# A change to a kernel

A Trainium2 kernel in raw Bass. Each change is traced through the code before it is run; then its result is given, and at the end why.

## The inputs

From the reference program:

~~~python
kernel_name = 'mk_flamingo_gated_d2_seqx_r8_11a623'
~~~

The reference program's inputs, by name, type and shape:

~~~text
x: float32 [16, 128, 128]
ctx_1024: float32 [16, 128, 128]
g_xattn: float32 [2]
g_ffn: float32 [2]
L0_xattn_Wq: float32 [128, 128]
L0_xattn_bq: float32 [128]
L0_xattn_Wk: float32 [128, 128]
L0_xattn_bk: float32 [128]
L0_xattn_Wv: float32 [128, 128]
L0_xattn_bv: float32 [128]
L0_xattn_Wo: float32 [128, 128]
L0_xattn_bo: float32 [128]
L0_ffn_router_w: float32 [128, 8]
L0_ffn_router_b: float32 [8]
L0_ffn_w1: float32 [8, 128, 1024]
L0_ffn_w2: float32 [8, 512, 128]
L1_xattn_w_q: float32 [128, 128]
L1_xattn_w_k: float32 [128, 128]
L1_xattn_w_v: float32 [128, 128]
L1_xattn_w_o: float32 [128, 128]
L1_ffn_W1: float32 [8, 128, 512]
L1_ffn_b1: float32 [8, 512]
L1_ffn_W2: float32 [8, 512, 128]
L1_ffn_b2: float32 [8, 128]
~~~

## The kernel

This version passes the check below. Parts that the changes do not touch are left out, as marked.

~~~python
import numpy as np
import concourse.bass as bass
from concourse import mybir
from contextlib import ExitStack
class Chain:
    def __init__(self, eng, sem):
        self.eng, self.sem, self.k = eng, sem, 0
    def link(self, ins):
        ins.then_inc(self.sem, 1)
        self.k += 1
        self.eng.wait_ge(self.sem, self.k)
def wait(eng, sem, count):
    if count > 0:
        eng.wait_ge(sem, count)
FFN = (512, 512)
def build(nc, A, out):
    f32, bf16, i32 = mybir.dt.float32, mybir.dt.bfloat16, mybir.dt.int32
    ALU, ACT, AX = mybir.AluOpType, mybir.ActivationFunctionType, mybir.AxisListType.X
    ds = bass.ds
    NB, T, D = A["x"].shape
    H, HD = 16, 8
    NE = A["rw"].shape[1]
    F0, F1 = FFN
    C0, C1 = F0 // T, F1 // T
    W0, W1 = 3 * F0, 2 * F1 + C1
    G, GB = 4, NB // 4
    GT = GB * T
    NTOK = NB * T
    KD = NTOK // T - 1
    K = NE + KD
    KP = K + 1
    TT = NTOK // T
    NI = 2 * TT + NE - 1
    NJ = NI + 1
    BLOCK = 8
    R = 4
    RW = 2 * R
    XR, AHEAD, FIRST = 8, 6, 4
    EPS = 1e-5
    GUESS, K1, K2 = 0x5F1FFFF9, 0.703952253, 2.38924456
    VSCALE = (0.375 * K1 ** 5) ** -2
# ... lines 42 to 47 stand in the diff
    WARM = (20, 22, 30, 10, 10, 14, 2, 3, 2, 4)
    ctx = ExitStack()
    def sb(name, shape, dt=f32):
        return ctx.enter_context(nc.sbuf_tensor(name, shape, dt))
    def sem(name):
        return ctx.enter_context(nc.semaphore(name))
    def bc(ap, at, n):
        shape = list(ap.shape)
        return ap.unsqueeze(at).broadcast_to(shape[:at] + [n] + shape[at:])
    def scratch(name, shape, dt=f32):
        return nc.dram_tensor(name, shape, dt, kind="Internal").ap()
    with ctx:
        band_d = scratch("band_d", (NB, 2 * T))
        kparts_d = scratch("kparts_d", (2 * PARTS - 1, HD * H, NTOK), bf16)
        qparts_d = scratch("qparts_d", (PARTS, HD * H, NTOK), bf16)
        rows_d = {k: scratch(f"rows_{k}_d", (NTOK, 2 * D)) for k in "bd"}
        back_d = scratch("back_d", (NTOK + K * T, D))
        b2pair_d = scratch("b2pair_d", (NE, D))
        bank = [ctx.enter_context(nc.psum_tensor(f"bank{i}", [128, 512], f32)) for i in range(4)]
        pairA = ctx.enter_context(nc.psum_tensor("pairA", [128, 2, 512], f32))
        pairB = ctx.enter_context(nc.psum_tensor("pairB", [128, 2, 512], f32))
# ... lines 69 to 81 stand in the diff
        iota_p = sb("iota_p", [128, T])
        iota_pb = sb("iota_pb", [128, T], bf16)
        place_b = sb("place_b", [128, NB], bf16)
        part = sb("part", [128, 1])
        spare = sb("spare", [128, KP])
        edge = sb("edge", [128, 2])
        two_of = sb("two_of", [128, 2])
        slot_of = sb("slot_of", [128, TT])
        gates = sb("gates", [128, 4])
        tg = sb("tg", [128, 4])
        half_gate = sb("half_gate", [128, 1])
        wq0, wk0, wv0, wo0 = (sb(n, [128, 128]) for n in ("wq0", "wk0", "wv0", "wo0"))
        wq1, wk1, wv1, wo1 = (sb(n, [128, 128]) for n in ("wq1", "wk1", "wv1", "wo1"))
        bqk = sb("bqk", [1, 2, 128])
        bo_row = sb("bo_row", [1, 128])
        bv_col = sb("bv_col", [128, 1])
        rw = sb("rw", [128, NE])
        rb = sb("rb", [128, NE])
        len_row = sb("len_row", [1, 128])
        b2a = sb("b2a", [NE, D])
        b2b = sb("b2b", [NE, D])
        x = sb("x", [128, NB, D])
        xn = sb("xn", [128, NB, D])
        ctx_s = sb("ctx_s", [128, NB, D])
        big = sb("big", [128, NB, 128])
        ctxT = sb("ctxT", [128, NTOK])
# ... lines 108 to 114 stand in the diff
        less_f = sb("less_f", [128, NE + 1])
# ... lines 116 to 123 stand in the diff
        anT = sb("anT", [128, T])
        identb = sb("identb", [128, 128], bf16)
        st = sb("st", [128, NB, 6])
        lnv = sb("lnv", [128, 8, NB])
        lni = sb("lni", [128, NB], i32)
        sums = sb("sums", [NB, 128])
        sumsT = sb("sumsT", [128, 2, NB])
        ks_sb = sb("ks_sb", [NB, 128])
        prod = sb("prod", [NB, 128])
        sm = sb("sm", [NB, 5, HD])
        band = sb("band", [NB, 2 * T])
        wvo = sb("wvo", [128, 128])
        bvo = sb("bvo", [128, 128])
        gt = sb("gt", [128, 2, 512])
        parts = sb("parts", [128, G, PARTS, GT], bf16)
        res = sb("res", [128, 2, GT])
        ohr = sb("ohr", [128, NB, NB])
        fill_b = sb("fill_b", [128, 512], bf16)
        logit = sb("logit", [128, NB, NE])
        lw = sb("lw", [128, 3, NB, NE])
        oh = sb("oh", [128, NB, NE])
        ohb = sb("ohb", [128, NB + 1, NE], bf16)
        r16 = sb("r16", [128, 8, NB])
        cnt = sb("cnt", [128, 3, NE])
# ... lines 148 to 155 left out
        mp3 = sb("mp3", [128, PARTS, NB], bf16)
        mprest = sb("mprest", [128, NB])
        ohm = ctx_s[:, :, :].rearrange("p b d -> p (b d)").bitcast(bf16)[:, 0:NB * 3 * KP].rearrange("p (b a k) -> p b a k", a=3, k=KP)
# ... lines 159 to 170 left out
        xs = qs[:, :, :, :].rearrange("p a h t -> p (a h t)").bitcast(f32).rearrange("p (r d) -> p r d", r=TT)
        wring = sb("wring", [128, RW, W0])
        b2r = sb("b2r", [128, R, D])
        xt = qs[:, 0, :, :].rearrange("p h t -> p (h t)").bitcast(f32).rearrange("p (r d) -> p r d", r=XR)
        xtT = sb("xtT", [128, 2, T])
        sil = prob[:, 0, :, :].rearrange("p (b c) t -> p b (c t)", b=2)
        act = prob[:, 1, :, :].rearrange("p (b c) t -> p b c t", b=2)
        ysb = sb("ysb", [128, R, D])
        S = {}
        def s(name):
            if name not in S:
                S[name] = sem("s_" + name)
            return S[name]
# ... lines 184 to 191 left out
        def stats(eng, b):
            return eng.bn_stats(st[:, b, :].rearrange("p a d -> p (a d)"), x[:, b, :].rearrange("p a d -> p (a d)"))
        def rstd(eng, c, nth, lo=0, hi=NB):
# ... lines 195 to 220 left out
        def normalise(nth, who, own=True):
            before_ = dict(xn_made)
            for queue, name, one in ((DV, "D", norm_dve), (AC, "A", norm_act), (PO, "P", norm_dve)):
# ... lines 224 to 239 left out
        def warm(eng, bank_, n):
            for _ in range(n):
                eng.matmul(bank_, onesb[:, :], fill_b[:, :], start=True, stop=True)
# ... lines 243 to 251 left out
            eng.dma_start(bo_row[:, :], A["bo"]).then_inc(s("w0"), 16)
            eng.dma_start(bv_col[:, :], A["bv"]).then_inc(s("w0"), 16)
            for n, t in (("wk1", wk1), ("wv1", wv1), ("wq1", wq1), ("wo1", wo1)):
                eng.dma_start(t[:, :], A[n]).then_inc(s("w1"), 16)
            eng.dma_start(rw[:, :], A["rw"]).then_inc(s("w1"), 16)
            eng.dma_start(rb[:, :], A["rb"].broadcast_to((128, NE))).then_inc(s("w1"), 16)
            eng.dma_start(b2a[:, :], A["b2"]).then_inc(s("w1"), 16)
            eng.dma_start(b2b[0:NE - 1, :], A["b2"][1:NE, :]).then_inc(s("w1"), 16)
            eng.dma_start(b2b[NE - 1:NE, :], A["b2"][0:1, :]).then_inc(s("w1"), 16)
        SP.append(loads_sp)
        def first_weights(wts, which):
            def sp(eng):
                for e in which:
                    eng.dma_start(wring[:, e, 0:wts.shape[2]], wts[e:e + 1].rearrange("a p w -> (a p) w")).then_inc(s(f"w_in{e}"), 16)
            SP.append(sp)
        first_weights(A["wts0"], range(3))
        def loads_act(eng):
            for g in range(G // 2, G):
                load_x(eng, g)
            eng.dma_start(gates[:, :], A["gates"].broadcast_to((128, 4))).then_inc(s("gates"), 16)
            for g in range(G):
                eng.dma_start(ctx_s[:, g * GB:(g + 1) * GB, :], A["ctx"][g * GB:(g + 1) * GB].rearrange("b t d -> t b d")).then_inc(s(f"ctx{g}"), 16)
            eng.wait_ge(s("gates"), 16)
            eng.activation(tg[:, :], gates[:, :], ACT.Tanh).then_inc(s("tg"), 1)
# ... lines 276 to 296 stand in the diff
            eng.iota(iota_p[:, :], pattern=[[1, T]], base=0, channel_multiplier=0, allow_small_or_imprecise_dtypes=True)
            eng.iota(iota_pb[:, :], pattern=[[1, T]], base=0, channel_multiplier=0, allow_small_or_imprecise_dtypes=True)
            eng.iota(part[:, :], pattern=[[0, 1]], base=0, channel_multiplier=1, allow_small_or_imprecise_dtypes=True)
            eng.iota(spare[:, :], pattern=[[T, KP]], base=NTOK, channel_multiplier=1, allow_small_or_imprecise_dtypes=True)
            eng.iota(edge[:, :], pattern=[[T, 2]], base=0, channel_multiplier=T, allow_small_or_imprecise_dtypes=True)
            eng.iota(two_of[:, :], pattern=[[2, 2]], base=0, channel_multiplier=2, allow_small_or_imprecise_dtypes=True)
            eng.iota(slot_of[:, :], pattern=[[T, TT]], base=0, channel_multiplier=1, allow_small_or_imprecise_dtypes=True)
            eng.memset(ohb[:, :, :], 0.0)
            eng.memset(pre[:, :, :], 0.0)
            eng.memset(band[:, :], 0.0).then_inc(s("c0"), 1)
            eng.wait_ge(s("c0"), 3)
            eng.affine_select(out=two_of[:, 1:2], in_=two_of[:, 1:2], compare_op=ALU.not_equal, fill=1000.0,
# ... lines 309 to 330 stand in the diff
        def a_stats(eng):
            c = chain(eng, "dve")
            for b in range(NB):
                if b % GB == 0:
                    eng.wait_ge(s(f"x_in{b // GB}"), 16)
                i = stats(eng, slice(b, b + 1))
            c.link(i)
# ... lines 338 to 344 stand in the diff
            for g in range(G):
                eng.wait_ge(s("ctxT"), g + 1)
                i = eng.reduce_sum(sumsT[:, 1, g * GB:(g + 1) * GB], ctxT[:, g * GT:(g + 1) * GT].rearrange("p (b t) -> p b t", t=T), AX)
# ... lines 348 to 356 stand in the diff
                    eng.wait_ge(s("ctxT"), g - 1)
                for j in range(GB):
                    i = eng.transpose(bank[g % 2][:, j * T:(j + 1) * T], ctx_s[:, g * GB + j, :], ident[:, :])
                i.then_inc(s("ctxTp"), 1)
            eng.wait_ge(s("ohr"), 1)
            for b in range(NB):
                eng.matmul(bank[4][0:NB, 0:D], ohr[:, b, :], x[:, b, :], start=(b == 0), stop=False)
            i = eng.matmul(bank[4][0:NB, 0:D], NMR, onesf[:, :], start=False, stop=True)
            i.then_inc(s("xsum"), 1)
            eng.wait_ge(s("w0"), 16 * 8)
            eng.matmul(bank[3][:, 0:128], wv0[:, :], wo0[:, :], start=True, stop=True)
            eng.matmul(bank[3][:, 128:256], bv_col[:, 0:1].broadcast_to((128, 128)), wo0[:, :], start=True, stop=False)
            eng.matmul(bank[3][:, 128:256], onesf[0:1, :], bo_row[:, :], start=False, stop=True).then_inc(s("wvop"), 1)
            eng.wait_ge(s("sums"), 1)
            eng.transpose(bank[5][:, 0:NB], sums[:, :], ident[0:NB, 0:NB]).then_inc(s("sumsTp"), 1)
            eng.wait_ge(s("sumsT"), 1)
            eng.wait_ge(s("csum"), 1)
            for j, w in enumerate((wq0, wk0)):
                eng.matmul(bank[6 + j][0:NB, 0:128], sumsT[:, j, :], w[:, :], start=True, stop=False)
                i = eng.matmul(bank[6 + j][0:NB, 0:128], len_row[0:1, 0:NB], bqk[0:1, j, :], start=False, stop=True)
            i.then_inc(s("qksum"), 1)
            eng.wait_ge(s("ctxT"), G)
            eng.wait_ge(s("w1"), 16 * 9)
            eng.wait_ge(s("wvo"), 1)
            for g in range(G):
                i = eng.matmul(bank[g], wk1[:, :], ctxT[:, g * GT:(g + 1) * GT], start=True, stop=True)
# ... lines 383 to 385 left out
        def a_act(eng):
            for g in range(G):
                eng.wait_ge(s("ctxTp"), g + 1)
                eng.activation(ctxT[:, g * GT:(g + 1) * GT], bank[g % 2], ACT.Copy).then_inc(s("ctxT"), 1)
# ... lines 390 to 392 left out
            eng.wait_ge(s("tg"), 1)
            eng.wait_ge(s("w1"), 16 * 9)
            eng.activation(wvo[:, :], bank[3][:, 0:128], ACT.Copy, scale=tg[:, 0:1])
            eng.activation(bvo[:, :], bank[3][:, 128:256], ACT.Copy, scale=tg[:, 0:1]).then_inc(s("wvo"), 1)
            eng.wait_ge(s("sumsTp"), 1)
            eng.activation(sumsT[:, 0, :], bank[5][:, 0:NB], ACT.Copy).then_inc(s("sumsT"), 1)
            eng.activation(wo1[:, :], wo1[:, :], ACT.Copy, scale=tg[:, 1:2])
            for g in range(G):
                if g == 2:
                    eng.wait_ge(s("corr"), 1)
                    eng.activation(sm[:, 3, :], sm[:, 0, :], ACT.Exp, bias=sm[:, 2, 0:1], scale=1.0 / (H * T)).then_inc(s("corre"), 1)
# ... lines 404 to 406 left out
        def a_dve(eng):
# ... lines 408 to 411 left out
            c.link(eng.reduce_sum(sm[:, 0, :], prod[:, :].rearrange("p (h c) -> p c h", c=HD), AX))
            c.link(eng.reduce_max(sm[:, 1, 0:1], sm[:, 0, :], AX))
            eng.tensor_scalar(sm[:, 2, 0:1], sm[:, 1, 0:1], -1.0 / (H * T), None, ALU.mult).then_inc(s("corr"), 1)
# ... lines 415 to 417 left out
            eng.wait_ge(s("consts"), 1)
            eng.tensor_scalar(band[:, T - HD:T], sm[:, 3, :], sm[:, 4, 1:2], None, ALU.mult)
            eng.tensor_scalar(band[:, 2 * T - HD:2 * T - 1], sm[:, 3, 0:HD - 1], sm[:, 4, 1:2], None, ALU.mult).then_inc(s("band"), 1)
        DV.append(a_dve)
        def a_pool(eng):
            eng.wait_ge(s("wvo"), 1)
            eng.wait_ge(s("xsum"), 1)
            eng.tensor_tensor(x[:, :, :], x[:, :, :], bc(bvo[:, :], 1, NB), ALU.add).then_inc(s("xb"), 1)
# ... lines 426 to 453 left out
        def k_sp(eng):
            v = kparts_d.rearrange("i p t -> p i t")
            for g in range(G):
                eng.wait_ge(s("kp"), g + 1)
                mine = slice(g * GT, (g + 1) * GT)
                eng.dma_start(v[:, 0:PARTS, mine], parts[:, g, :, :]).then_inc(s("kparts_d"), 16)
                eng.dma_start(v[:, PARTS:, mine], parts[:, g, 0:PARTS - 1, :]).then_inc(s("kparts_d"), 16)
        def ctxmix_pe(eng):
# ... lines 462 to 468 left out
            for g in range(G):
# ... lines 470 to 472 left out
                for j in range(GB):
                    b = g * GB + j
                    i = eng.matmul(bank[4 + g % 2][:, j * T:(j + 1) * T], ctx_s[:, b, :], big[:, b, :], start=True, stop=True)
# ... lines 476 to 487 left out
        def ctxmix_dve(eng):
            eng.wait_ge(s("xb"), 1)
            for g in range(G):
# ... lines 491 to 494 left out
                for j in range(GB):
                    i = stats(eng, slice(g * GB + j, g * GB + j + 1))
# ... lines 497 to 507 left out
        def floor_div(eng, c, dst, tmp, src, n, more=0):
            c.link(eng.tensor_scalar(tmp, src, 1.0 / n, (more + 0.5) / n - 0.5, ALU.mult, ALU.add))
            nearest(eng, c, dst, tmp)
        def values():
            def v_pe(eng):
                for g in range(G):
# ... lines 514 to 516 left out
                    for j in range(GB):
                        i = eng.matmul(bank[g % 2][:, j * 128:(j + 1) * 128], ctxT[:, g * GT + j * T:g * GT + (j + 1) * T], wv1[:, :],
# ... lines 519 to 528 left out
        def row_out(eng, tag, g, half, src):
            v = rows_d[tag].rearrange("(b t) (w d) -> w t b d", t=T, w=2)[half]
# ... lines 531 to 556 left out
        def route_b(xn_ready):
            rank_pe(1)
            values()
            def dve(eng):
# ... lines 561 to 580 left out
                for half in (slice(0, NB // 2), slice(NB // 2, NB)):
                    eng.tensor_tensor(ohp[:, half, :], bc(iota_pb[:, :], 1, NB // 2), bc(place_b[:, half], 2, T), ALU.is_equal).then_inc(s("hot"), 1)
# ... lines 583 to 613 left out
        def route_d(xn_ready):
# ... lines 615 to 617 left out
            base, crossed, first, back = of_tile[:, 0:2], of_tile[:, 2:4], of_tile[:, 4:5], of_tile[:, 5:6]
            expert, wrap, away, low, gate = (job[:, k, :] for k in range(5))
            at_tile, at_back, segTp, of_job = bank[3][0:1, 0:NJ], bank[3][0:1, 64:64 + NJ], bank[3][0:TT, 128:128 + T], bank[3][:, 256:256 + NJ]
            def dve(eng):
# ... lines 622 to 633 left out
                for half in (slice(0, NB // 2), slice(NB // 2, NB)):
                    eng.tensor_tensor(ohp[:, half, :], bc(iota_pb[:, :], 1, NB // 2), bc(place_b[:, half], 2, T), ALU.is_equal).then_inc(s("hot"), 1)
# ... lines 636 to 648 left out
                c.link(eng.tensor_tensor(base, two_of[0:TT, :], crossed, ALU.add))
                eng.tensor_tensor(back, first, base[:, 0:1], ALU.subtract)
                c.link(eng.tensor_tensor(begun[:, 0:2, :], bc(iota_p[0:TT, 0:NJ], 1, 2), bc(base, 2, NJ), ALU.is_ge))
# ... lines 652 to 665 left out
                eng.tensor_scalar(low, away, -1.0, half_gate[:, 0:1], ALU.is_ge, ALU.mult)
# ... lines 667 to 673 left out
            def pe2(eng):
# ... lines 675 to 688 left out
                eng.transpose(segTp, seg[:, :], ident[:, :]).then_inc(s("job_sums"), 1)
# ... lines 690 to 708 left out
        def b_pe(eng):
# ... lines 710 to 715 left out
            for g in range(G):
# ... lines 717 to 719 left out
                for j in range(GB):
                    i = eng.transpose(bank[g % 2][:, j * T:(j + 1) * T], xn[:, g * GB + j, :], ident[:, :])
# ... lines 722 to 726 left out
        def b_act(eng):
# ... lines 728 to 733 left out
            eng.activation(lw[:, 1, :, :], lw[:, 0, :, :], ACT.Exp).then_inc(s("lexp"), 1)
        AC.append(b_act)
        def b_dve(eng):
# ... lines 737 to 741 left out
            eng.wait_ge(s("consts"), 1)
# ... lines 743 to 751 left out
            eng.tensor_scalar(maxp[:, :], r16[:, 5, :], tg[:, 2:3], None, ALU.mult).then_inc(s("maxp"), 1)
# ... lines 753 to 755 left out
        def experts_b(wts, meanwhile):
            n = {k: s(f"{k}_b") for k in ("xTp", "xT", "h", "half", "act", "yp", "y")}
# ... lines 758 to 777 left out
            def turn_over(eng, t):
                wait(eng, n["xT"], t.k)
                wait(eng, *row_in(t))
                eng.transpose(bank[0][:, 0:T], xt[:, t.x, 0:D], ident[:, :]).then_inc(n["xTp"], 1)
            def up(eng, t):
# ... lines 783 to 786 left out
                P = (pairA, pairB)[t.bank]
                for f in range(2 * C0):
                    g_, o = divmod(f, C0)
                    i = eng.matmul(P[:, g_, o * T:(o + 1) * T], wring[:, slot, f * 128:(f + 1) * 128], xtT[:, t.bank, :],
# ... lines 791 to 820 left out
            def act_step(eng, t):
                wait(eng, n["h"], t.k + 1)
                wait(eng, n["act"], t.k - 1)
                eng.activation(sil[:, t.bank, :], (pairA, pairB)[t.bank][:, 0, :], ACT.Silu).then_inc(n["half"], 1)
# ... lines 825 to 841 left out
            def dve_step(eng, t):
# ... lines 843 to 846 left out
                wait(eng, n["half"], t.k + 1)
                wait(eng, n["yp"], t.k - 1)
                eng.tensor_tensor(act[:, t.bank, :, :].rearrange("p c t -> p (c t)"), (pairA, pairB)[t.bank][:, 1, :], sil[:, t.bank, :], ALU.mult)\
# ... lines 850 to 865 left out
            def gate_parts(eng):
# ... lines 867 to 872 left out
                for i in range(PARTS):
# ... lines 874 to 896 left out
        def experts_d(wts, gate):
            n = {k: s(f"{k}_d") for k in ("xTp", "xT", "h", "half", "act", "yp", "y")}
# ... lines 899 to 926 left out
            def turn_over(eng, t):
                wait(eng, n["xT"], t - 1)
                wait(eng, *row_in(t))
                eng.transpose(bank[0][:, t % 2 * T:(t % 2 + 1) * T], xs[:, t, 0:D], ident[:, :]).then_inc(n["xTp"], 1)
            def up(eng, i, tau):
                wait(eng, n["xT"], min(i // 2 + 1, TT))
                wait(eng, n["act"], i - 1)
                wait(eng, n["half"], i - 1)
                wait(eng, *weights_in(i))
                P = (pairA, pairB)[i % 2]
                for f in range(C1):
                    g_, o = divmod(f, C1 // 2)
                    j = eng.matmul(P[:, g_, o * T:(o + 1) * T], wring[:, i % RW, f * 128:(f + 1) * 128],
                                   xT_all[:, ds(tau, 1), :].rearrange("p a t -> p (a t)"), start=True, stop=True)
                j.then_inc(n["h"], 1)
            def down(eng, i):
                wait(eng, n["act"], i + 1)
                wait(eng, n["half"], i + 1)
# ... lines 945 to 964 left out
            def relu_act(eng):
                for i in range(NI):
# ... lines 967 to 969 left out
                    for c_ in range(C1 // 2):
                        j = eng.activation(act[:, i % 2, c_, :], (pairA, pairB)[i % 2][:, 0, c_ * T:(c_ + 1) * T], ACT.Relu,
                                           bias=wring[:, i % RW, F1 + c_:F1 + c_ + 1])
                    j.then_inc(n["half"], 1)
            AC.append(relu_act)
            def relu_dve(eng, i):
# ... lines 976 to 978 left out
                for c_ in range(C1 // 2, C1):
                    o = c_ - C1 // 2
                    j = eng.tensor_scalar(act[:, i % 2, c_, :], (pairA, pairB)[i % 2][:, 1, o * T:(o + 1) * T],
# ... lines 982 to 1014 left out
                eng.indirect_dma_start(out=xs[:, t, :], out_offset=None, in_=rows_d["d"],
                                       in_offset=bass.IndirectOffsetOnAxis(ap=inv_i[:, 0, t:t + 1], axis=0)).then_inc(xt_in[t % XR], 16)
            def gather_b2(eng, t):
                eng.indirect_dma_start(out=b2r[:, t % R, :], out_offset=None, in_=b2pair_d,
                                       in_offset=bass.IndirectOffsetOnAxis(ap=b2_i[:, t:t + 1], axis=0)).then_inc(b2_in[t % R], 16)
            def scatter(eng, t):
                wait(eng, n["y"], last_job(t) + 1)
                wait(eng, s("xb2"), t + 1)
                eng.indirect_dma_start(out=out.rearrange("b t d -> (b t) d"), out_offset=bass.IndirectOffsetOnAxis(ap=inv_i[:, 0, t:t + 1], axis=0),
                                       in_=xs[:, t, D:2 * D], in_offset=None).then_inc(s("y_out_d"), 16)
            def pool(eng):
                eng.wait_ge(s("gather"), 2)
                eng.wait_ge(s("rows_d"), 16 * 2 * G)
                for t in range(XR):
                    gather(eng, t)
                eng.wait_ge(s("b2_i"), 1)
                for t in range(R):
                    gather_b2(eng, t)
                for t in range(TT):
                    scatter(eng, t)
                    if t + XR < TT:
                        gather(eng, t + XR)
                    if t + R < TT:
                        gather_b2(eng, t + R)
# ... lines 1039 to 1053 stand in the diff
        QS = HD ** -0.5
        CHUNKS = ((0, 2), (2, 2), (4, 4), (8, 4), (12, 4))
        NCH, EARLY = len(CHUNKS), 2
        def cols(k):
            b, n = CHUNKS[k]
            return b // GB, slice(b % GB * T, (b % GB + n) * T), n * T
        xn_before = dict(xn_made)
        def ready_c(eng, k):
            if k < 2:
                eng.wait_ge(s("xnD"), xn_before["D"] + k + 1)
                eng.wait_ge(s("xnA"), xn_before["A"] + k + 1)
            else:
                eng.wait_ge(s("xnA"), xn_before["A"] + 2 + 2 * (k - 1))
                eng.wait_ge(s("xnP"), xn_before["P"] + 2 * (k - 1))
        xn_made["D"] += 2
        xn_made["A"] += 2 + 6
        xn_made["P"] += 6
        def t_bank(k):
            return bank[k] if k < EARLY else bank[2]
        def p_bank(k):
            return bank[2 + k] if k < EARLY else bank[3]
        def q_transposes(eng, k):
            b, n = CHUNKS[k]
            ready_c(eng, k)
# ... lines 1078 to 1080 left out
            for j in range(n):
                i = eng.transpose(t_bank(k)[:, j * T:(j + 1) * T], xn[:, b + j, :], ident[:, :])
# ... lines 1083 to 1133 left out
        def q_pool(eng):
            q_second(eng, 0)
            q_second(eng, 1)
            eng.wait_ge(s("rstd"), RSTD_C)
            for b in (6, 7, 10, 11, 14, 15):
                norm_dve(eng, b).then_inc(s("xnP"), 1)
        PO.append(q_pool)
        def q_dve(eng):
            c = chain(eng, "dve")
            def take(g):
                eng.wait_ge(s(f"x_in{g}"), 32)
                for j in range(GB):
                    i = stats(eng, slice(g * GB + j, g * GB + j + 1))
                return i
            c.link(take(0))
            rstd(eng, c, RSTD_C0, 0, GB)
            norm_dve(eng, 0).then_inc(s("xnD"), 1)
            norm_dve(eng, 2).then_inc(s("xnD"), 1)
            take(1)
            q_rest(eng, 0)
            take(2)
            q_rest(eng, 1)
            q_third(eng, 0)
            c.link(take(3))
# ... lines 1158 to 1164 stand in the diff
            def on(self, k):
                return 0 <= self.u - k < NU
            def unit(self, k):
                return self.u - k
            def batch(self, k):
                return (self.u - k) // 2
            def half(self, k):
                return (self.u - k) % 2
            def pair(self, k):
                return ((self.u - k) // 2) % 2
        def units(step):
            def run(eng):
                for u in range(NU + LAG + 1):
                    step(eng, At(u))
            return run
        def c_sp(eng):
            def write(k):
                g, mine, w = cols(k)
                b = CHUNKS[k][0]
                eng.wait_ge(s("qp"), k + 1)
                eng.dma_start(qparts_d[:, :, b * T:b * T + w].rearrange("i p t -> p i t"), parts[:, g, :, mine]).then_inc(s(f"qparts{k}"), 16)
            def load_queries(pair):
                v = qparts_d.rearrange("i (d h) t -> (i d) h t", h=H)[:, :, pair * 2 * T:(pair + 1) * 2 * T]
                for j in range(PARTS):
                    eng.dma_start(qslot[pair % SLOTS][j * PARTS * HD:(j + 1) * PARTS * HD, :, :], v).then_inc(s(f"qk{pair % SLOTS}"), 16)
            for pair in range(2):
                write(pair)
                eng.wait_ge(s(f"qparts{pair}"), 16)
                load_queries(pair)
            write(2)
            eng.wait_ge(s("qparts2"), 16)
            load_queries(2)
            for pair in range(SLOTS, NB // 2):
# ... lines 1198 to 1204 stand in the diff
        first_weights(A["wts1"], range(2))
        def x3_out(eng):
            for g in range(G):
                eng.wait_ge(s("x3"), (g + 1) * GB)
                row_out(eng, "d", g, 1, x)
# ... lines 1210 to 1272 stand in the diff
        def c_act(eng):
            def step(eng, at):
# ... lines 1275 to 1299 stand in the diff
            def step(eng, at):
                if at.on(0):
                    wait(eng, s("S"), at.unit(0) + 1)
                    wait(eng, s("mparts"), at.unit(1))
                    eng.reduce_max(maxi[:, at.half(0), :], pairA[:, :, :].rearrange("p a (h t) -> p (a h) t", t=T), AX).then_inc(s("mx"), 1)
                late = EARLY + at.u // 2 - 1
                if at.u % 2 == 0:
                    if EARLY < late <= NCH:
# ... lines 1308 to 1328 stand in the diff
            c = chain(eng, "pool")
            eng.wait_ge(s("v"), G)
            def step(eng, at):
                if at.on(0):
                    wait(eng, s("mx"), at.unit(0) + 1)
                    wait(eng, s("mT"), at.unit(1))
                    m, rest = maxi[:, at.half(0), :], mrest[:, at.half(0), :]
                    mp = mparts[:, at.half(0), 0:PARTS * HU].rearrange("p (i h) -> p i h", h=HU)
                    eng.tensor_tensor(mp[:, 0, :], zeros[:, :], m, ALU.subtract)
                    c.link(eng.tensor_tensor(rest, zeros[:, :], m, ALU.subtract))
                    c.link(eng.tensor_tensor(rest, rest, mp[:, 0, :], ALU.subtract))
                    c.link(eng.tensor_tensor(mp[:, 1, :], rest, zeros[:, :], ALU.subtract))
                    eng.tensor_tensor(mp[:, 2, :], rest, mp[:, 1, :], ALU.subtract).then_inc(s("mparts"), 1)
# ... lines 1342 to 1354 stand in the diff
            eng.wait_ge(s("st_d"), NB)
            rstd(eng, chain(eng, "dve"), RSTD_D)
        DV.append(d_rstd)
        ready_d = normalise(RSTD_D, "AAAD", own=False)
        def d_dve(eng):
            c = chain(eng, "dve")
            a_, b_, c_, d_, e_, up = (r16[:, k, :] for k in range(6))
            first = ohr[:, :, 0:2]
            c.link(eng.tensor_tensor(first, x[:, :, 0:2], bc(MEAN, 2, 2), ALU.subtract))
            c.link(eng.tensor_tensor(first, first, bc(RSTD, 2, 2), ALU.mult))
            c.link(eng.tensor_tensor(a_, first[:, :, 0], first[:, :, 1], ALU.add))
            eng.tensor_scalar(d_, a_, 0.0, 2.0, ALU.is_ge, ALU.mult)
            c.link(eng.scalar_tensor_tensor(b_, a_, -1.0, a_, ALU.mult, ALU.max))
            nearest(eng, c, c_, b_)
            c.link(eng.tensor_tensor(up, c_, b_, ALU.is_gt))
            c.link(eng.tensor_tensor(c_, c_, up, ALU.subtract))
            c.link(eng.scalar_tensor_tensor(e_, d_, -1.0, c_, ALU.add, ALU.mult))
            floor_div(eng, c, c_, b_, e_, NE)
            c.link(eng.scalar_tensor_tensor(d_, c_, -float(NE), e_, ALU.mult, ALU.add))
            eng.tensor_tensor(ohb[:, 0:NB, :], bc(iota_e[:, :], 1, NB), bc(d_, 2, NE), ALU.is_equal).then_inc(s("oh"), 1)
            c.link(eng.tensor_tensor(less_h[:, :, :], bc(iota_p[:, 0:NE + 1], 1, NB), bc(d_, 2, NE + 1), ALU.is_gt))
            c.link(eng.tensor_reduce(less_f[:, :], less_h[:, :, :].rearrange("p b e -> p e b"), AX, ALU.add))
            eng.tensor_copy(less_s[:, :], less_f[:, :]).then_inc(s("less"), 1)
            c.link(eng.tensor_tensor(oh[:, :, :], bc(iota_e[:, :], 1, NB), bc(d_, 2, NE), ALU.is_equal))
# ... lines 1379 to 1385 left out
def kernel(x, ctx_1024, g_xattn, g_ffn, L0_xattn_Wq, L0_xattn_bq, L0_xattn_Wk, L0_xattn_bk, L0_xattn_Wv, L0_xattn_bv,
# ... lines 1387 to 1394 left out
    def rows(w):
        return w.reshape(8, -1, 128, 128).transpose(0, 2, 1, 3).reshape(8, 128, -1)
    a = {k: np.asarray(v) for k, v in locals().items() if not callable(v) and hasattr(v, "shape")}
    arrays = {
# ... lines 1399 to 1404 left out
        "wts0": np.concatenate([a["L0_ffn_w1"], rows(a["L0_ffn_w2"])], axis=2),
        "wq1": dh(a["L1_xattn_w_q"].T), "wk1": dh(a["L1_xattn_w_k"].T), "wv1": a["L1_xattn_w_v"].T, "wo1": a["L1_xattn_w_o"].T,
        "wts1": np.concatenate([a["L1_ffn_W1"], a["L1_ffn_b1"].reshape(8, 4, 128).transpose(0, 2, 1), rows(a["L1_ffn_W2"])], axis=2),
# ... lines 1408 to 1416 left out
~~~

## The check

Each version is built for the chip and then run in the instruction-level simulator with its race detector on. The run must end, and the outputs must be finite and agree with the reference within bounds. A version can fail by a data race, a semaphore race, a deadlock, NaN or inf, wrong values, a read of memory that it has not written, or a refusal by the build. The simulator fills memory that was never written with NaN and refuses most reads of bytes that still belong to an earlier tile.

## Change 1, to the kernel above

~~~diff
--- before.py
+++ after.py
@@ -42,6 +42,8 @@
     ROUND = 1.5 * 2.0 ** 23
     PARTS = 3
     SK = PARTS * PARTS * HD
+    SM = SK + PARTS
+    ONES = 1.0019378662109375
     HU = H // 2
     NU = 2 * NB
     VW = 16
@@ -69,13 +71,12 @@
         bank += [pairA[:, 0, :], pairA[:, 1, :], pairB[:, 0, :], pairB[:, 1, :]]
         for i in range(4):
             bank[i] = bank[i][:, :]
-        mTp = bank[0].bitcast(bf16)[0:SK, 0:T]
+        mTp = bank[0].bitcast(bf16)[0:PARTS * HU, 0:T]
         ident = sb("ident", [128, 128])
         before = sb("before", [128, 128], bf16)
         onesb = sb("onesb", [128, 128], bf16)
         onesf = sb("onesf", [128, 128])
         onehot_b = sb("onehot_b", [128, NB, NB])
-        pick = sb("pick", [SK, HU, T], bf16)
         iota_e = sb("iota_e", [128, NE])
         iota_tile = sb("iota_tile", [1, KD])
         first_of = sb("first_of", [128, NE])
@@ -108,7 +109,7 @@
         vals = sb("vals", [128, NB, D])
         vpad = sb("vpad", [128, 2, H // 2, 2, 3 * VW])
         qs = sb("qs", [128, 2, H, 2 * T], bf16)
-        ks = sb("ks", [SK, 2, H, 2 * T], bf16)
+        ks = sb("ks", [96, 2, H, 2 * T], bf16)
         prob = sb("prob", [128, 2, HU, T])
         maxi = sb("maxi", [128, 2, HU])
         less_h = sb("less_h", [128, NB, NE + 1])
@@ -116,8 +117,8 @@
         less_s = sb("less_s", [128, NE + 1], bf16)
         zeros = sb("zeros", [128, HU])
         mrest = sb("mrest", [128, 2, HU])
-        mparts = sb("mparts", [128, 2, SK], bf16)
-        mrow = sb("mrow", [SK, 2, T], bf16)
+        mparts = sb("mparts", [128, 2, PARTS * HU], bf16)
+        mrow = sb("mrow", [PARTS * HU, 2, T], bf16)
         osb = sb("osb", [128, 2 * T])
         rl = sb("rl", [128, H])
         an = sb("an", [128, D])
@@ -276,21 +277,19 @@
         AC.append(loads_act)
         def consts(eng):
             eng.memset(onesb[:, :], 1.0)
-            eng.memset(fill_b[:, :], 0.0).then_inc(s("fill"), 1)
+            eng.memset(fill_b[:, :], 0.0).then_inc(s("first_consts"), 1)
             eng.memset(ident[:, :], 0.0).then_inc(s("c0"), 1)
             eng.wait_ge(s("c0"), 1)
             eng.affine_select(out=ident[:, :], in_=ident[:, :], compare_op=ALU.not_equal, fill=1.0,
-                              base=0, pattern=[[-1, 128]], channel_multiplier=1).then_inc(s("ident"), 1)
+                              base=0, pattern=[[-1, 128]], channel_multiplier=1).then_inc(s("first_consts"), 1)
             eng.memset(onehot_b[:, :, :], 0.0).then_inc(s("c0"), 1)
             eng.memset(onesf[:, :], 1.0)
             eng.memset(zeros[:, :], 0.0)
             eng.memset(len_row[:, :], float(T))
             eng.wait_ge(s("c0"), 2)
             eng.affine_select(out=onehot_b[:, :, :], in_=onehot_b[:, :, :], compare_op=ALU.not_equal, fill=1.0,
-                              base=0, pattern=[[1, NB], [-1, NB]], channel_multiplier=0).then_inc(s("onehot"), 1)
+                              base=0, pattern=[[1, NB], [-1, NB]], channel_multiplier=0).then_inc(s("first_consts"), 1)
             eng.memset(before[:, :], 1.0)
-            eng.memset(pick[:, :, :], 0.0)
-            eng.memset(mparts[:, :, :], 0.0)
             eng.iota(iota_e[:, :], pattern=[[1, NE]], base=0, channel_multiplier=0, allow_small_or_imprecise_dtypes=True)
             eng.iota(iota_tile[:, :], pattern=[[1, KD]], base=0, channel_multiplier=0, allow_small_or_imprecise_dtypes=True)
             eng.iota(first_of[:, :], pattern=[[-T, NE]], base=T * (NE - 1), channel_multiplier=0, allow_small_or_imprecise_dtypes=True)
@@ -309,22 +308,18 @@
                               base=1 - TT, pattern=[[0, 1]], channel_multiplier=1)
             eng.affine_select(out=before[:, :], in_=before[:, :], compare_op=ALU.is_gt, fill=0.0,
                               base=0, pattern=[[1, 128]], channel_multiplier=-1)
-            for i in range(PARTS):
-                eng.affine_select(out=pick[:, :, :], in_=pick[:, :, :], compare_op=ALU.not_equal, fill=1.0,
-                                  base=-i * HU, pattern=[[-1, HU], [0, T]], channel_multiplier=1).then_inc(s("c0"), 1)
-                eng.wait_ge(s("c0"), 4 + i)
             eng.tensor_copy(identb[:, :], ident[:, :])
             eng.memset(vpad[:, :, :, :, :], 0.0).then_inc(s("c0"), 1)
-            eng.wait_ge(s("c0"), 4 + PARTS)
+            eng.wait_ge(s("c0"), 4)
             eng.memset(vpad[:, :, :, :, HD:HD + 1], 1.0).then_inc(s("consts"), 1)
+            eng.memset(ks[64:96, :, :, :].rearrange("p a h t -> p (a h t)").bitcast(f32), ONES).then_inc(s("consts"), 1)
             eng.wait_ge(s("w1"), 16 * 9)
             eng.wait_ge(s("tg"), 1)
-            eng.tensor_scalar(half_gate[:, :], tg[:, 3:4], 0.5, None, ALU.mult).then_inc(s("half_gate"), 1)
+            eng.tensor_scalar(half_gate[:, :], tg[:, 3:4], 0.5, None, ALU.mult).then_inc(s("b2pair"), 1)
             eng.tensor_tensor(b2a[:, :], b2a[:, :], b2b[:, :], ALU.add).then_inc(s("b2pair"), 1)
-            eng.wait_ge(s("half_gate"), 1)
-            eng.wait_ge(s("b2pair"), 1)
+            eng.wait_ge(s("b2pair"), 2)
             eng.tensor_scalar(b2a[:, :], b2a[:, :], half_gate[0:NE, :], None, ALU.mult).then_inc(s("b2pair"), 1)
-            eng.wait_ge(s("b2pair"), 2)
+            eng.wait_ge(s("b2pair"), 3)
             eng.dma_start(b2pair_d, b2a[:, :]).then_inc(s("b2pair_d"), 16)
             eng.wait_ge(s("b2pair_d"), 16)
         PO.append(consts)
@@ -338,7 +333,7 @@
             rstd(eng, c, RSTD_A)
         DV.append(a_stats)
         def a_weights(eng):
-            eng.wait_ge(s("onehot"), 1)
+            eng.wait_ge(s("first_consts"), 3)
             eng.tensor_tensor(ohr[:, :, :], onehot_b[:, :, :], bc(RSTD, 2, NB), ALU.mult).then_inc(s("ohr"), 1)
         DV.append(a_weights)
         def a_csum(eng):
@@ -348,9 +343,9 @@
             i.then_inc(s("csum"), 1)
         DV.append(a_csum)
         def a_pe(eng):
-            eng.wait_ge(s("fill"), 1)
+            eng.wait_ge(s("first_consts"), 1)
             warm(eng, bank[7], WARM[0])
-            eng.wait_ge(s("ident"), 1)
+            eng.wait_ge(s("first_consts"), 2)
             for g in range(G):
                 eng.wait_ge(s(f"ctx{g}"), 16)
                 if g >= 2:
@@ -1039,15 +1034,17 @@
             PO.append(pool)
         SLOTS = 3
         def wide(buf):
-            return buf.bitcast(bf16)[0:SK, :].rearrange("p (h t) -> p h t", h=H)
-        qslot = [qs[0:SK, 0, :, :], qs[0:SK, 1, :, :], wide(ctxT[:, :])]
-        kslot = [ks[:, 0, :, :], ks[:, 1, :, :], wide(ctx_s[:, :, :].rearrange("p b d -> p (b d)"))]
+            return buf.bitcast(bf16)[0:SM, :].rearrange("p (h t) -> p h t", h=H)
+        qslot = [qs[0:SM, 0, :, :], qs[0:SM, 1, :, :], wide(ctxT[:, :])]
+        kslot = [ks[0:SM, 0, :, :], ks[0:SM, 1, :, :], wide(ctx_s[:, :, :].rearrange("p b d -> p (b d)"))]
         def load_keys(eng, pair):
             for j in range(PARTS):
                 v = kparts_d[j:j + PARTS].rearrange("i (d h) t -> (i d) h t", h=H)[:, :, pair * 2 * T:(pair + 1) * 2 * T]
                 eng.dma_start(kslot[pair % SLOTS][j * PARTS * HD:(j + 1) * PARTS * HD, :, :], v).then_inc(s(f"qk{pair % SLOTS}"), 16)
         def early_keys(eng):
             eng.wait_ge(s("kparts_d"), 16 * 2 * G)
+            eng.wait_ge(s("consts"), 2)
+            eng.dma_start(kslot[2][SK:SM, :, :], kslot[0][SK:SM, :, :]).then_inc(s("ones"), 16)
             for pair in range(SLOTS):
                 load_keys(eng, pair)
         experts_b(A["wts0"], early_keys)
@@ -1158,7 +1155,7 @@
             q_third(eng, 1)
             rstd(eng, c, RSTD_C, GB, NB)
         DV.append(q_dve)
-        LAG = 9
+        LAG = 11
         class At:
             def __init__(self, u):
                 self.u = u
@@ -1198,7 +1195,7 @@
                 if pair % 2 == 0:
                     write(pair // 2 + 1)
                     eng.wait_ge(s(f"qparts{pair // 2 + 1}"), 16)
-                wait(eng, s("ST"), (pair - SLOTS + 1) * 4)
+                eng.wait_ge(s("ST"), (pair - SLOTS + 1) * 4)
                 load_keys(eng, pair)
                 load_queries(pair)
         SP.append(c_sp)
@@ -1210,63 +1207,62 @@
         SP.append(x3_out)
         def c_pe(eng):
             eng.wait_ge(s("qr1"), EARLY)
-            def heads(unit):
+            eng.wait_ge(s("ones"), 16)
+            def heads(unit, rows):
                 pair, off, u = unit // 4, (unit // 2) % 2 * T, unit % 2
                 q_, k_ = qslot[pair % SLOTS], kslot[pair % SLOTS]
-                return [(h, q_[:, u * HU + h, off:off + T], k_[:, u * HU + h, off:off + T]) for h in range(HU)]
+                return [(h, q_[0:rows, u * HU + h, off:off + T], k_[0:rows, u * HU + h, off:off + T]) for h in range(HU)]
             def step(eng, at):
                 if at.on(0):
                     if at.u % 4 == 0:
                         pair = at.u // 4
                         eng.wait_ge(s(f"qk{pair % SLOTS}"), (pair // SLOTS + 1) * 16 * 2 * PARTS)
                     wait(eng, s("mx"), at.unit(0))
-                    for h, q_, k_ in heads(at.unit(0)):
+                    for h, q_, k_ in heads(at.unit(0), SK):
                         i = eng.matmul(pairA[:, h // 4, (h % 4) * T:(h % 4 + 1) * T], q_, k_, start=True, stop=True)
                     i.then_inc(s("S"), 1)
                     if at.u < 2:
                         warm(eng, bank[1], WARM[6])
-                if at.on(2):
-                    wait(eng, s("mrow"), at.unit(1))
-                    wait(eng, s("P"), at.unit(2))
-                    for h, q_, k_ in heads(at.unit(2)):
-                        o = pairB[:, h // 4, (h % 4) * T:(h % 4 + 1) * T]
-                        eng.matmul(o, k_, q_, start=True, stop=False)
-                        i = eng.matmul(o, pick[:, h, :], mrow[:, at.half(2), :], start=False, stop=True)
+                if at.on(4):
+                    eng.wait_ge(s(f"mrow_in{at.half(4)}"), 16 * (at.batch(4) + 1))
+                    wait(eng, s("P"), at.unit(4))
+                    for h, q_, k_ in heads(at.unit(4), SM):
+                        i = eng.matmul(pairB[:, h // 4, (h % 4) * T:(h % 4 + 1) * T], k_, q_, start=True, stop=True)
                     i.then_inc(s("ST"), 1)
+                if at.on(5):
+                    u = at.half(5)
+                    wait(eng, s("P"), at.unit(4))
+                    if u == 0:
+                        wait(eng, s("osb"), at.batch(5))
+                        wait(eng, s("vp"), at.batch(3))
+                    for odd in range(2):
+                        for p in range(HU // 2):
+                            v = vpad[:, at.pair(5), u * (HU // 2) + p, :, :].rearrange("p o w -> p (o w)")
+                            i = eng.matmul(bank[1][32 * p:32 * p + 32, u * T:(u + 1) * T], v[:, 32 * odd:32 * odd + 32],
+                                           prob[:, at.half(5), 2 * p + odd, :], start=(odd == 0), stop=(odd == 1),
+                                           tile_position=(0, 32 * p))
+                    i.then_inc(s("O"), 1)
                 if at.on(1):
                     wait(eng, s("mparts"), at.unit(0))
                     wait(eng, s("mrow"), at.unit(1))
                     eng.transpose(mTp, mparts[:, at.half(1), :], identb[:, :]).then_inc(s("mT"), 1)
-                if at.on(3):
-                    u = at.half(3)
-                    wait(eng, s("P"), at.unit(2))
-                    if u == 0:
-                        wait(eng, s("osb"), at.batch(3))
-                        wait(eng, s("vp"), at.batch(1))
-                    for odd in range(2):
-                        for p in range(HU // 2):
-                            v = vpad[:, at.pair(3), u * (HU // 2) + p, :, :].rearrange("p o w -> p (o w)")
-                            i = eng.matmul(bank[1][32 * p:32 * p + 32, u * T:(u + 1) * T], v[:, 32 * odd:32 * odd + 32],
-                                           prob[:, at.half(3), 2 * p + odd, :], start=(odd == 0), stop=(odd == 1),
-                                           tile_position=(0, 32 * p))
-                    i.then_inc(s("O"), 1)
                 late = EARLY + at.u // 2
                 if late < NCH:
                     (q_product if at.u % 2 else q_transposes)(eng, late)
-                if at.u % 2 == 0 and at.on(6):
-                    wait(eng, s("osb"), at.batch(4))
-                    wait(eng, s("an"), at.batch(6))
+                if at.u % 2 == 0 and at.on(8):
+                    wait(eng, s("osb"), at.batch(6))
+                    wait(eng, s("an"), at.batch(8))
                     eng.wait_ge(s("xcT"), NCH)
                     for j in range(2):
                         i = eng.transpose(bank[2][:, j * 128:(j + 1) * 128], osb[:, j * 128:(j + 1) * 128], ident[:, :])
                     i.then_inc(s("oT"), 1)
-                if at.u % 2 == 1 and at.on(7):
-                    wait(eng, s("an"), at.batch(5))
-                    wait(eng, s("x3"), at.batch(7))
+                if at.u % 2 == 1 and at.on(9):
+                    wait(eng, s("an"), at.batch(7))
+                    wait(eng, s("x3"), at.batch(9))
                     eng.wait_ge(s("qr1"), NCH)
                     eng.transpose(bank[3][:, 0:T], an[:, :], ident[:, :]).then_inc(s("anTp"), 1)
-                if at.u % 2 == 0 and at.on(8):
-                    wait(eng, s("anT"), at.batch(6))
+                if at.u % 2 == 0 and at.on(10):
+                    wait(eng, s("anT"), at.batch(8))
                     eng.matmul(bank[3][:, T:T + D], anT[:, :], wo1[:, :], start=True, stop=True).then_inc(s("proj"), 1)
             units(step)(eng)
         PE.append(c_pe)
@@ -1275,25 +1271,31 @@
                 late = EARLY + (at.u - 1) // 2
                 if at.u >= 2 and at.u % 2 == 0 and late < NCH:
                     q_first(eng, late)
-                if at.u % 2 == 1 and at.on(5):
-                    wait(eng, s("O"), at.unit(3))
-                    wait(eng, s("oT"), at.batch(5))
+                if at.u % 2 == 1 and at.on(7):
+                    wait(eng, s("O"), at.unit(5))
+                    wait(eng, s("oT"), at.batch(7))
                     eng.activation(osb[:, :], bank[1][:, 0:2 * T], ACT.Copy).then_inc(s("osb"), 1)
-                if at.on(2):
-                    wait(eng, s("ST"), at.unit(1))
-                    wait(eng, s("O"), at.unit(3))
-                    eng.activation(prob[:, at.half(2), :, :].rearrange("p h t -> p (h t)"), pairB[:, :, :].rearrange("p a t -> p (a t)"), ACT.Exp)\
+                if at.on(4):
+                    wait(eng, s("ST"), at.unit(3))
+                    wait(eng, s("O"), at.unit(5))
+                    eng.activation(prob[:, at.half(4), :, :].rearrange("p h t -> p (h t)"), pairB[:, :, :].rearrange("p a t -> p (a t)"), ACT.Exp)\
                        .then_inc(s("P"), 1)
                 if at.on(1):
                     wait(eng, s("mT"), at.unit(0))
-                    wait(eng, s("ST"), at.unit(2))
+                    wait(eng, s(f"mrow_in{at.half(1)}"), 16 * at.batch(1))
                     eng.activation(mrow[:, at.half(1), :], mTp, ACT.Copy).then_inc(s("mrow"), 1)
                 if at.u % 2 == 1 and late < NCH:
                     q_copy(eng, late)
-                if at.u % 2 == 1 and at.on(7):
-                    wait(eng, s("anTp"), at.batch(5))
-                    wait(eng, s("proj"), at.batch(7))
+                if at.u % 2 == 1 and at.on(9):
+                    wait(eng, s("anTp"), at.batch(7))
+                    wait(eng, s("proj"), at.batch(9))
                     eng.activation(anT[:, :], bank[3][:, 0:T], ACT.Copy).then_inc(s("anT"), 1)
+                if at.on(1):
+                    unit = at.unit(1)
+                    pair, off, u = unit // 4, (unit // 2) % 2 * T, unit % 2
+                    eng.wait_ge(s("mrow"), unit + 1)
+                    eng.dma_start(qslot[pair % SLOTS][SK:SM, u * HU:(u + 1) * HU, off:off + T],
+                                  mrow[:, at.half(1), :]).then_inc(s(f"mrow_in{at.half(1)}"), 16)
             units(step)(eng)
         AC.append(c_act)
         def c_dve(eng):
@@ -1308,21 +1310,21 @@
                         q_third(eng, late - 1)
                     if EARLY <= late < NCH:
                         q_rest(eng, late)
-                if at.u % 2 == 0 and at.on(6):
-                    wait(eng, s("oT"), at.batch(4))
-                    wait(eng, s("anTp"), at.batch(6))
+                if at.u % 2 == 0 and at.on(8):
+                    wait(eng, s("oT"), at.batch(6))
+                    wait(eng, s("anTp"), at.batch(8))
                     v = bank[2][:, 0:H * VW].rearrange("p (h c) -> p h c", c=VW)
                     eng.reciprocal(rl[:, :], v[:, :, HD]).then_inc(s("rl"), 1)
-                    wait(eng, s("rl"), at.batch(4))
+                    wait(eng, s("rl"), at.batch(6))
                     eng.tensor_tensor(an[:, :].rearrange("p (h c) -> p h c", c=HD), v[:, :, 0:HD], bc(rl[:, :], 2, HD), ALU.mult)\
                        .then_inc(s("an"), 1)
-                if at.u % 2 == 0 and at.on(8):
-                    wait(eng, s("proj"), at.batch(6))
-                    xb = x[:, at.batch(8):at.batch(8) + 1, :].rearrange("p a d -> p (a d)")
+                if at.u % 2 == 0 and at.on(10):
+                    wait(eng, s("proj"), at.batch(8))
+                    xb = x[:, at.batch(10):at.batch(10) + 1, :].rearrange("p a d -> p (a d)")
                     eng.tensor_tensor(xb, bank[3][:, T:T + D], xb, ALU.add).then_inc(s("x3"), 1)
-                if at.u % 2 == 1 and at.on(9):
-                    wait(eng, s("x3"), at.batch(9) + 1)
-                    stats(eng, slice(at.batch(9), at.batch(9) + 1)).then_inc(s("st_d"), 1)
+                if at.u % 2 == 1 and at.on(11):
+                    wait(eng, s("x3"), at.batch(11) + 1)
+                    stats(eng, slice(at.batch(11), at.batch(11) + 1)).then_inc(s("st_d"), 1)
             units(step)(eng)
         DV.append(c_dve)
         def c_pool(eng):
@@ -1342,13 +1344,13 @@
                 late = EARLY + at.u // 2 - 1
                 if at.u % 2 == 0 and EARLY <= late < NCH:
                     q_second(eng, late)
-                if at.u % 2 == 1 and at.on(1):
-                    b = at.batch(1)
+                if at.u % 2 == 1 and at.on(3):
+                    b = at.batch(3)
                     wait(eng, s("O"), (b - 1) * 2)
-                    eng.tensor_copy(vpad[:, at.pair(1), :, :, 0:HD].rearrange("p q o d -> p (q o) d"),
+                    eng.tensor_copy(vpad[:, at.pair(3), :, :, 0:HD].rearrange("p q o d -> p (q o) d"),
                                     vals[:, b:b + 1, :].rearrange("p a (h d) -> p (a h) d", h=H))\
                        .then_inc(s("vp"), 1)
-            for u in range(NU):
+            for u in range(NU + 3):
                 step(eng, At(u))
         PO.append(c_pool)
         def d_rstd(eng):
~~~

### Trace

1. The hunks, in order.
- Constants: `SM = SK + PARTS` = 72 + 3 = 75, and `ONES`.
- `mTp` shrinks to 24 partitions of bank 0, and `pick` goes.
- `ks` grows from 72 to 96 partitions.
- `mparts` becomes [128, 2, 24] and `mrow` [24, 2, T].
- `consts`, first part: `fill`, `ident` and `onehot` merge into `first_consts`; the `pick` and `mparts` memsets go.
- `consts`, second part: the `pick` loop goes with its `c0` waits; a memset of `ks[64:96]` adds a second `consts` increment; `half_gate` merges into `b2pair`.
- `a_weights` and `a_pe` wait on `first_consts` at 3, 1 and 2.
- `qslot` and `kslot` span 75 rows; `early_keys` waits `consts` 2 and copies rows 72:75 into `kslot[2]` on `ones`.
- `LAG` goes from 9 to 11, and one `wait` in `c_sp` becomes `wait_ge`.
- `c_pe`: ST at lag 4 over 75 rows, O at lag 5, tail stages at 8, 9 and 10.
- `c_act`: lags move by 2; a new DMA takes `mrow` into `qslot[...][72:75]` on `mrow_in0/1`.
- `c_dve`: lags move by 2.
- `c_pool`: the `vpad` copy at lag 3, loop to `NU + 3`.

2. Merged semaphores. Can `first_consts >= 1` be met by the wrong increment? All three come from Pool. The Trainium skill (GPSIMD Engine Reference) says an instruction completes when all eight cores have finished it, and each core takes the broadcast instructions in turn. The increments therefore land as fill, ident, onehot. Its warning about cores running ahead concerns cross-core reads, and `wait_ge(c0, 1)` and `wait_ge(c0, 2)` still stand before the two selects. The same argument orders `consts` 1 (vpad) before 2 (`ks`). `b2pair >= 2` needs both producers, and `>= 3` precedes the DMA. Four names go and four arrive.

3. `c0` count: ident 1, `onehot_b` 2, `band` 3, `vpad` 4, which matches `wait_ge(c0, 4)`. The removed waits 4, 5 and 6 ordered the `pick` selects. The neighbour `tensor_copy(identb, ident)` still follows `wait_ge(c0, 3)`, on an instruction later than the ident select.

4. `ONES`: 0x3F803F80 has mantissa 0x003F80 = 16256, and 16256 / 2^23 = 0.00193786621. The fp32 word holds two bf16 values 1.0. The memset is on SBUF, legal for Pool, over partitions 64 to 95 with 4096 words each. It also covers rows 64:72, which `load_keys` overwrites; `wait_ge(consts, 2)` stands before those loads and before the read of `kslot[0][72:75]`.

5. The `ones` DMA writes `ctx_s` rows 72:75, also the home of `ohm`. What orders `early_keys` after the readers of `ctx_s` lies in lines left out. `c_pe` begins with `wait_ge(ones, 16)`, and later `load_keys` calls write rows 0:72 only, so the ones persist in all three slots.

6. First writers. `mparts` lost its memset, but Pool writes `mp[:, 0..2, :]`, all 24 columns, before `mparts` increments. The transpose of [128, 24] fills `mTp` [24, 128] in bf16, an even count. S reads `heads(..., SK)`, rows 0:72, so it never touches rows 72:75 of `qslot`.

7. The new DMA. The destination is [3, 8, 128] and the source [24, 128], 3072 elements each, both with partitions in dim 0. Source row i·8 + h goes to row 72 + i, head u·8 + h, the order of `"p (i h) -> p i h"`. The Trainium skill (DMA: Bandwidth & Descriptors) picks the engine count as the largest divisor, up to 16, of both slowest dims, here 3 for sizes 3 and 24, so sides split differently are a described case. Whether this builder accepts unequal shapes is not in the printed lines. ST then sums 72 products plus 1.0 times three parts of minus the maximum, the value that the `pick` matmul added.

8. `mrow_in` counts. The same skill page warns that two DMAs in flight on one semaphore can fill each other's count. Unit 0 is issued at ACT step 1 on `mrow_in0`, after `wait_ge(mrow, 1)`. Unit 2 comes at step 3, behind `wait(mrow_in0, 16 * 1)`, so unit 0 has fully landed before unit 2 is issued, and `mrow[:, 0]` is free to rewrite. PE step 4 waits 16 for unit 0, step 6 waits 32 for unit 2, and step 35 waits `mrow_in1 >= 256` for unit 31, the sixteenth DMA there. One transfer is in flight per semaphore.

9. Is a row-72 block overwritten while ST still reads it? Unit 12 reuses slot 0, same heads and offset as unit 0. Its DMA follows `wait(mT, 13)`, from the transpose at PE step 13, while ST of unit 0 ran at step 4. The Trainium skill (TensorE: Matmul & The Clock Gate) says matmuls start and end in program order, which closes it. Unit 8, the first writer in `ctxT`, sits behind S of unit 8 and its `qk2` wait.

10. Core loop, step u. PE ST(u-4) waits `P >= u-4`, the exp at ACT step u-1. ACT exp(u-4) waits `ST >= u-3` and `O >= u-5`; unit u-6 last read that half of `prob`. O(u-5) waits `P >= u-4`, its own exp. At step 36 this is 32, the total. The transpose at step 10 needs `mparts >= 10` (Pool step 9) and `mrow >= 9` (ACT step 9). No stage waits on a later stage of itself.

11. `vp` and `osb`. Batch b is copied at Pool step 2b+3 after `O >= 2b-2`, reached at PE step 2b+2. O of unit 2b at step 2b+5 waits `vp >= b+1`. Batch 15 needs Pool step 33, inside `range(35)`. The `osb` copy of batch 3 at ACT step 13 waits `O >= 8` (PE step 12) and `oT >= 3` (PE step 12), and PE step 13 waits `osb >= 4` before it writes bank 1 again. That copy is first in its ACT step, so no cycle forms.

12. Tail. For batch b: `oT` at PE 2b+8 with `osb >= b+1`, `an` at DVE 2b+8, `anTp` at PE 2b+9 with `x3 >= b`, `anT` at ACT 2b+9, `proj` at PE 2b+10, stats at DVE 2b+11. Batch 15 ends at step 41, below 44. Banks 2 and 3 keep the `xcT` and `qr1` waits.

13. `c_sp`: pair 3 waits `ST >= 4`, met at PE step 7, and PE needs it at step 12. Pair 7 waits 20, met at step 23, needed at 28. Space falls, since `pick` goes and `ks` keeps 16 KiB per partition.

14. No race, cycle, unwritten read or wrong value follows from the printed lines. The open points are a refusal of the unequal DMA shapes and the unseen ordering on `ctx_s`, both only possible. The riskiest new access is the DMA into `qslot[...][72:75]`, closed by `wait_ge(mrow, unit + 1)` before it and the `mrow_in` wait before ST. The version is expected to pass.

Verdict before the run: it passes the check (chance of passing: 74 in 100).

### Result

The version failed with a data race.

~~~text
RaceCondition: Serialization hazard (Pool instruction with Q7 core 4 writing SBUF partitions 64-79 then Pool instruction with Q7 core 0 writing SBUF partitions 64-79): the earlier instruction is Pool instruction #33 and engine Pool is only synchronized with Pool instructions through #32 when the current instruction issues; two Q7 cores both reading, or both writing, the same 16 SBUF partitions at the same time can corrupt data and hang the Pool engine (seen on trn2 hardware). Make the Pool engine wait for the earlier instruction's completion before it issues the current one.
Earlier instruction:
I-6355 :  PL Memset wait:S[s_c0]>=4 out=[dt.float32@vpad_set+8:[[1536, 128], [48, 32]]] mode=Const constant=1065353216  update:S[s_consts]++1
Current instruction:
I-6356 :  PL Memset out=[dt.float32@ks_set+262144:[[4096, 32], [1, 4096]]] mode=Const constant=1065369472  update:S[s_consts]++1
~~~

## Trying a fix

The message names two Pool memsets. The earlier, #33, writes 1.0 into `vpad` over 128 partitions from partition 0, so Q7 core 4 writes partitions 64-79. The current one is the added memset of `ks[64:96]`. Its cores are counted from partition 64, so core 0 writes 64-79. `wait_ge(s("c0"), 4)` covers Pool only through #32. Step 2 ordered the increments but missed that cores run ahead. A repair must make Pool wait for #33's completion, `consts` 1. The same slip follows: the `half_gate` `tensor_scalar` reads and writes from partition 0, so cores 4 and 5 meet partitions 64-95 while cores 0 and 1 may still fill `ks`; `w1` and `tg` do not order that. Pool must also wait for `consts` 2. Waits keep the memset and its rows.

~~~diff
--- before.py
+++ after.py
@@ -313,5 +313,7 @@
             eng.wait_ge(s("c0"), 4)
             eng.memset(vpad[:, :, :, :, HD:HD + 1], 1.0).then_inc(s("consts"), 1)
+            eng.wait_ge(s("consts"), 1)
             eng.memset(ks[64:96, :, :, :].rearrange("p a h t -> p (a h t)").bitcast(f32), ONES).then_inc(s("consts"), 1)
+            eng.wait_ge(s("consts"), 2)
             eng.wait_ge(s("w1"), 16 * 9)
             eng.wait_ge(s("tg"), 1)
~~~

Both sides of the `ks` memset are now separated by a completed Pool instruction, so its shifted core assignment cannot overlap `vpad` or `half_gate`. Each wait names an increment already issued by Pool, so no cycle forms, and no count or space changes. Waiters for `consts` 1 remain safe because increment 2 follows increment 1. The remaining risk is a fault hidden behind this early stop, in the new `mrow` DMA, the `ctx_s` rows or lines left out. Chance of passing: 83 in 100.

The patched version passed the check.

The run confirms that the two waits together pass, though not on a chip; neither was tried alone, so the wait for `consts` 2 is not proven necessary. The patch cures the fault and keeps the change, giving up only overlap between Pool neighbours. The first cause says that step 2 "missed that cores run ahead"; step 2 named that warning and limited it to "cross-core reads".

## Why change 1 failed

The rule that decides the case is the message's: two Q7 cores must not both write, or both read, the same 16 partitions at once, even where the tensors share no bytes. The Trainium skill (GPSIMD Engine Reference) adds that consecutive Pool instructions are no barrier between cores.

In the passing kernel the `vpad` memset of ones was followed in `consts` by no instruction starting at partition 64, so neighbouring Pool instructions there kept the same core on the same partitions. The message reports corruption and hangs on trn2 hardware, so a chip is at risk; no chip run is shown.

The trace in hindsight. Step 4 visited the new memset and checked its value, its legality ("The memset is on SBUF, legal for Pool, over partitions 64 to 95") and the DMAs behind it, but not its Pool neighbours. It is the only printed instruction in `consts` that starts at a partition other than 0, which called for asking which core serves it.

Step 2 set the danger aside: "Its warning about cores running ahead concerns cross-core reads". That reports the page's warning correctly, but wrongly takes it as the whole hazard: two cores writing the same partitions went unchecked. Its order of `consts` 1 before 2 says nothing about overlap between cores. Step 14's "No race" followed. It also called the DMA into `qslot[...][72:75]` the riskiest new access, while the access that failed was the `ks[64:96]` memset. The lines behind the two open points named there, unequal DMA shapes and `ctx_s`, stand unchanged in the patched version, which passed the simulator check.

To carry over. When a change brings together Pool compute instructions whose operands start at different partitions, work out which core serves each group of 16 partitions. Where two different cores would both write, or both read, one group, check that a wait for the earlier instruction's completion stands between the two instructions, even where the tensors differ.
